# A change to a kernel

A Trainium2 kernel in raw Bass. Each change is traced through the code before it is run; then its result is given, and at the end why.

## The inputs

From the reference program:

~~~python
kernel_name = 'mk_seq_preln_d2_jaxref_r4_9c5523'
~~~

The reference program's inputs, by name, type and shape:

~~~text
L0_attn_x: float32 [16, 512, 256]
L0_attn_Wq: float32 [256, 256]
L0_attn_bq: float32 [256]
L0_attn_Wk: float32 [256, 256]
L0_attn_bk: float32 [256]
L0_attn_Wv: float32 [256, 256]
L0_attn_bv: float32 [256]
L0_attn_Wo: float32 [256, 256]
L0_attn_bo: float32 [256]
L0_ffn_W_r: float32 [256, 256]
L0_ffn_W_k: float32 [256, 256]
L0_ffn_W_v: float32 [256, 256]
L0_ffn_mu_r: float32 [256]
L0_ffn_mu_k: float32 [256]
L1_attn_q_w: float32 [256, 256]
L1_attn_k_w: float32 [256, 256]
L1_attn_v_w: float32 [256, 256]
L1_attn_o_w: float32 [256, 256]
L1_ffn_wf: float32 [256, 256]
L1_ffn_uf: float32 [256, 256]
L1_ffn_bf: float32 [256]
L1_ffn_wi: float32 [256, 256]
L1_ffn_ui: float32 [256, 256]
L1_ffn_bi: float32 [256]
L1_ffn_wc: float32 [256, 256]
L1_ffn_uc: float32 [256, 256]
L1_ffn_bc: float32 [256]
L1_ffn_wo: float32 [256, 256]
L1_ffn_uo: float32 [256, 256]
L1_ffn_bo: float32 [256]
L1_ffn_in_c: float32 [256]
~~~

## The kernel

This version passes the check below.

~~~python
import concourse.bass as bass
from concourse import mybir
from contextlib import ExitStack
TERM = 16
Q_TERMS = (0, 1, 2, 0, 1, 0)
K_TERMS = (0, 0, 0, 1, 1, 2)
ROW_EXTRA = 6 * TERM
ROWS_ALIBI = 6
ROW_MAX = ROW_EXTRA + ROWS_ALIBI
ROWS = ROW_MAX + 2
W_NAMES = ("q0", "k0", "v0", "o0", "fr", "fk", "fv", "q1", "k1", "v1", "o1",
           "wf", "uf", "wi", "ui", "wc", "uc", "wo", "uo")
COL_NAMES = ("bq", "bk", "mu_r", "mu_k", "bf", "bi", "bc", "in_c")
ROW_NAMES = ("bv", "bo", "bo_rnn")
FIRST_WEIGHTS = 3
BEATS = 32
HALF_MAX = 20
LOOP_START = 2
B_TOTAL = 16
DENSE_BANKS = 3
LAST_BUFFERS = 8
def _steps():
    table = [[[] for _ in range(BEATS)] for _ in (0, 1)]
    def put(slot, beat, kind, layer, off, index=0):
        table[slot][beat].append((kind, layer, off, index))
    for slot in (0, 1):
        e_layer, e_off, m_layer, m_off = SLOTS[slot]
        p_layer, p_off, pm_layer, pm_off = SLOTS[1 - slot]
        before = 0 if slot else -1
        put(slot, 2, "back", p_layer, p_off + before, 3)
        for g in range(3):
            put(slot, 8 * g + 11, "back", e_layer, e_off, g)
        put(slot, 0, "maxT", pm_layer, pm_off + before, 1)
        put(slot, HALF_MAX, "maxT", m_layer, m_off, 0)
    put(0, 2, "norm1", 0, 1)
    put(0, 3, "unit1", 0, 1)
    for k in (0, 1):
        put(0, k, "v", 1, -1, k)
        put(0, 3 + k, "onT", 1, -2, k)
        put(0, 5 + k, "proj", 1, -2, k)
        put(0, 6 + k, "nT1", 0, 1, k)
        put(0, 10 + k, "nT4", 1, -2, k)
        put(0, 25 + 2 * k, "zo", 1, -2, k)
    put(0, 6, "norm4", 1, -2)
    put(0, 7, "unit4", 1, -2)
    for k, beat in enumerate((8, 9, 17, 18)):
        put(0, beat, "qk", 0, 1, k)
        put(0, beat + 2, "mid", 0, 1, k)
    for k, beat in enumerate((11, 13, 15, 19, 21, 23)):
        put(0, beat, "gates", 1, -2, k)
        put(0, beat + 1, "gates_end", 1, -2, k)
    put(0, 24, "recur", 1, -2, 0)
    put(0, 25, "recur", 1, -2, 1)
    for k in (0, 1):
        put(1, 3 + k, "onT", 0, 0, k)
        put(1, 5 + k, "proj", 0, 0, k)
        put(1, 8 + 4 * k, "v", 0, 1, k)
        put(1, 10 + k, "nT2", 0, 0, k)
        put(1, 14 + k, "fk", 0, 0, k)
        put(1, 16 + k, "fr", 0, 0, k)
        put(1, 18 + k, "fv", 0, 0, k)
        put(1, 23 + k, "nT3", 0, 0, k)
    put(1, 6, "norm2", 0, 0)
    put(1, 7, "unit2", 0, 0)
    put(1, 12, "mix", 0, 0, 0)
    put(1, 13, "mix", 0, 0, 1)
    put(1, 19, "norm3", 0, 0)
    put(1, 20, "unit3", 0, 0)
    for k in range(4):
        put(1, 25 + k, "qk", 1, 0, k)
        put(1, 27 + k, "mid", 1, 0, k)
    return table
SLOTS = ((0, 0, 1, -1), (1, -1, 0, 1))
BANKED = ("v", "onT", "proj", "nT1", "nT2", "nT3", "nT4", "gates", "zo", "qk", "fk", "fr", "fv", "back", "maxT")
STEPS = _steps()
ORDER = [s for slot in STEPS for beat in slot for s in beat if s[0] in BANKED]
PLACE = {s: n for n, s in enumerate(ORDER)}
assert len(PLACE) == len(ORDER)
IN_TURN = -(-len(ORDER) // DENSE_BANKS) * DENSE_BANKS
ORDER += [None] * (IN_TURN - len(ORDER))
OTHER_EXP = (-2, 1)
OTHER_MAX = (-2, 1)
MAX_COUNTS = (
    (0, 0, 0, 0, 0, 0, 1, 0, 1, 1, 1, 2, 1, 2, 1, 2, 1, 2, 1, 2, 1, 2, 1, 2, 1, 2, 0, 1, 1, 1, 1, 1),
    (1, 1, 1, 1, 1, 2, 1, 0, 0, 1, 1, 2, 0, 0, 1, 2, 2, 2, 1, 0, 0, 1, 0, 1, 1, 2, 2, 2, 1, 1, 1, 0))
assert all(len(c) == BEATS and sum(c) == 32 and sum(c[:HALF_MAX]) >= 16 for c in MAX_COUNTS)
def max_units(slot, beat):
    edge = sum(MAX_COUNTS[slot][:beat])
    units = range(edge, edge + MAX_COUNTS[slot][beat])
    return units[:1], units[1:]
PER_SEQ = dict(x_in=16, res_in=16, bias_added=1, x2_stored=16, x2_in=16, x3_stored=16, zo_stored=16,
               shifted_a=4, shifted=4, square=2, ffn_out=2, keep=1, new=1, state=1)
for _n in "1234":
    PER_SEQ.update({"stats" + _n: 4, "moments" + _n: 4, "eps" + _n: 1, "rstd" + _n: 1, "normed" + _n: 4,
                    f"nT{_n}_full": 2, f"nT{_n}_out": 2})
for _l in "01":
    PER_SEQ.update({k + _l: n for k, n in dict(
        v_full=2, v_out=2, onT_full=2, onT_out=2, proj_full=2, proj_out=2, qk_full=4, qk_high=4, qk_out=4,
        qk_mid=4, qk_low=4, back_full=4, recip=4, back_out=4, maxT_full=2, maxT_out=2, max_high=2, max_low=2,
        av_full=16, av_out=4,
        q_stored=16, k_stored=16, stack_lo=144, stack_hi=144, rows_lo=32, rows_hi=32).items()})
for _l in "01":
    for _b in "ab":
        PER_SEQ.update({k + _b + _l: 32 for k in ("max_full", "max_out", "score_full", "exp_out")})
PER_SEQ.update(gates_full1=6, gates_out1=6, zo_full1=2, zo_out1=2, fk_full0=2, fk_out0=2, fr_full0=2, fr_out0=2,
               fv_full0=2, fv_out0=2)
def freed_by(step):
    kind, layer, _, index = step
    name = kind + "_out" if kind[0] == "n" else f"{kind}_out{layer}"
    signals = [(name, index + 1)]
    if kind == "nT2":
        signals.append(("shifted_a", 2 * index + 2))
    return signals
def sequence_stack_kernel(nc, x, weights, columns, rows, ident_f, ident_b, causal, extra_q, extra_k, out):
    fp32, bf16 = mybir.dt.float32, mybir.dt.bfloat16
    ALU, ACT = mybir.AluOpType, mybir.ActivationFunctionType
    AX_X = mybir.AxisListType.X
    B, S, D = x.shape
    assert B == B_TOTAL
    H, HD = 16, 16
    V_HEAD = HD + 1
    V_ROW = V_HEAD * (H - 1) + 32
    NT = S // 128
    NC = D // 128
    EPS = 1e-5
    SCALE = float(HD) ** -0.5
    parts_dram = [[nc.dram_tensor(f"parts_{n}{layer}", (3, NC * 128, S), bf16, kind="Internal").ap() for n in "qk"]
                  for layer in (0, 1)]
    x2_dram = nc.dram_tensor("x_after_layer0", (B, S, D), fp32, kind="Internal").ap()
    x3_dram = nc.dram_tensor("x_after_attention1", (B, S, D), fp32, kind="Internal").ap()
    zo_dram = nc.dram_tensor("output_gate_input", (B, S, D), fp32, kind="Internal").ap()
    ctx = ExitStack()
    with ctx:
        def sb(name, shape, dt=fp32):
            return ctx.enter_context(nc.sbuf_tensor(name, shape, dt))
        W = sb("W", [128, len(W_NAMES), NC, D])
        col = sb("col", [128, len(COL_NAMES), NC])
        half = sb("half", [128, 2, NC])
        one_minus = sb("one_minus", [128, 2, NC])
        row = sb("row", [128, len(ROW_NAMES), D])
        idf = sb("idf", [128, 128])
        idb = sb("idb", [128, 128], bf16)
        msk = sb("msk", [128, 128], bf16)
        zero_col = sb("zero_col", [128, 1])
        x_sb = sb("x_sb", [128, NT, D])
        xres = [sb("xres0", [128, NT, D]), sb("xres1", [128, NT, D])]
        stat = sb("stat", [128, NT, 6])
        mom = sb("mom", [128, NT, 2])
        var_eps = sb("var_eps", [128, NT])
        minus_half = sb("minus_half", [128, NT])
        rstd = sb("rstd", [128, NT])
        eps = sb("eps", [128, NT])
        credit_cell = sb("credit_cell", [128, 2 + LAST_BUFFERS])
        wait_cell = sb("wait_cell", [128, 2])
        h_sb = sb("h_sb", [128, NT, D])
        on = [sb("on0", [128, NT, D]), sb("on1", [128, NT, D])]
        hT = sb("hT", [128, NC, S + 1])
        hN = sb("hN", [128, NC, S])
        rest = sb("rest", [128, 2, S])
        parts = sb("parts", [128, 2, 3, NC, S], bf16)
        Qs = [sb(f"Qs{n}", [128, H, S], bf16) for n in (0, 1)]
        Ks = [sb(f"Ks{n}", [128, H, S], bf16) for n in (0, 1)]
        V = [sb(f"V{n}", [128, NT, V_ROW]) for n in (0, 1)]
        mx = [sb(f"mx{n}", [128, 2, NT, 8]) for n in (0, 1)]
        mparts = sb("mparts", [128, NT, 2, 8], bf16)
        mT = sb("mT", [16, S], bf16)
        P = sb("P", [128, 2, 4, S])
        oT = sb("oT", [128, S])
        rcp = sb("rcp", [128, NT, 4])
        mix = sb("mix", [128, 2, NC, S])
        act2 = sb("act2", [128, NC, S])
        gate_r = sb("gate_r", [128, NT, D])
        c2 = sb("c2", [128, NC, S])
        SC = ctx.enter_context(nc.psum_tensor("SC", [128, 2, S], fp32))
        MX = ctx.enter_context(nc.psum_tensor("MX", [128, 2, S], fp32))
        AV = ctx.enter_context(nc.psum_tensor("AV", [128, S], fp32))
        DN = ctx.enter_context(nc.psum_tensor("DN", [128, DENSE_BANKS, S], fp32))
        sem = {n: ctx.enter_context(nc.semaphore(n)) for n in PER_SEQ}
        for n in ("consts_in", "weights_in", "state_weights", "memsets", "halves", "state_set", "cu_full", "cu_out",
                  "zsum", "ztanh", "zfinal",
                  *(f"z_{n}{p}" for n in ("in", "stored") for p in range(LAST_BUFFERS))):
            sem[n] = ctx.enter_context(nc.semaphore(n))
        def w(name):
            return W[:, W_NAMES.index(name), :, :]
        def c_(name, c):
            i = COL_NAMES.index(name)
            return col[:, i, c:c + 1]
        credited = ("state", "x3_stored", *(f"z_stored{p}" for p in range(LAST_BUFFERS)))
        class Turn:
            def __init__(self, eng):
                self.eng, self.n, self.i = eng, {}, None
            def done(self, ins, name, by=1):
                self.n[name] = self.n.get(name, 0) + by
                ins.then_inc(sem[name], by)
            def need(self, name, off, n):
                value = self.i * PER_SEQ[name] + (off * PER_SEQ[name] + n + (name in credited))
                if isinstance(value, int):
                    value = min(value, B * PER_SEQ[name] + (name in credited))
                else:
                    assert (LOOP_START + off) * PER_SEQ[name] + n + (name in credited) > 0, name
                if not isinstance(value, int) or value > 0:
                    self.eng.wait_ge(sem[name], value)
            def has(self, off):
                return not isinstance(self.i, int) or 0 <= self.i + off < B
            def steps(self, slot, beat):
                for step in STEPS[slot][beat]:
                    if self.has(step[2]):
                        yield step
            def run(self, body, behind={}):
                for i in range(-1, LOOP_START):
                    self.i = i
                    body()
                    if i in behind:
                        behind[i]()
                self.n = {}
                with self.eng.Fori(LOOP_START, B - 1) as i:
                    self.i = i
                    body()
                for name, n in self.n.items():
                    assert n == PER_SEQ[name], (name, n, PER_SEQ[name])
                for i in (B - 1, B, B + 1):
                    self.i = i
                    body()
        def bank(step):
            return DN[:, PLACE[step] % DENSE_BANKS, :]
        def heads_of_V(layer, k):
            tiles = V[layer][:, 2 * k:2 * k + 2, 0:V_HEAD * H]
            return tiles.rearrange("p t (h d) -> p t h d", d=V_HEAD)[:, :, :, 0:HD]
        def token_tiles(ap):
            return ap.rearrange("p (t d) -> p t d", d=D)
        def dram(ap, i):
            if isinstance(i, int):
                return ap[i].rearrange("(t p) d -> p t d", p=128)
            return ap[bass.ds(i, 1)].rearrange("o (t p) d -> p (o t) d", p=128)
        def gate_in(p):
            return Ks[p // 4][:].rearrange("p h n -> p (h n)").bitcast(fp32)[:, p % 4 * NT * D:(p % 4 + 1) * NT * D]
        def x_last(p):
            return Qs[p // 4][:].rearrange("p h n -> p (h n)").bitcast(fp32)[:, p % 4 * NT * D:(p % 4 + 1) * NT * D]
        block = ctx.enter_context(nc.Block())
        @block.sync
        def _(sp):
            by_feature = weights.rearrange("w (c p) n -> p w c n", p=128)
            for dst, src in ((W[:, 0:FIRST_WEIGHTS], by_feature[:, 0:FIRST_WEIGHTS]),
                             (col[:], columns),
                             (idf[:], ident_f), (idb[:], ident_b), (msk[:], causal),
                             (Qs[0][ROW_EXTRA:ROWS], extra_q[0]), (Qs[1][ROW_EXTRA:ROWS], extra_q[1]),
                             (Ks[0][ROW_EXTRA:ROWS], extra_k), (Ks[1][ROW_EXTRA:ROWS], extra_k)):
                sp.dma_start(dst, src).then_inc(sem["consts_in"], 16)
            for r in range(len(ROW_NAMES)):
                sp.dma_start(row[:, r, :], rows[r:r + 1, :].partition_broadcast(128)).then_inc(sem["consts_in"], 16)
            sp.dma_start(W[:, FIRST_WEIGHTS:], by_feature[:, FIRST_WEIGHTS:]).then_inc(sem["weights_in"], 16)
            t = Turn(sp)
            where = {}
            def at(off):
                return where[off]
            def store_parts(layer, off, sides=(0, 1)):
                for side in sides:
                    t.need(f"qk_low{layer}", off, 2 * side + 2)
                    t.done(sp.dma_start(parts_dram[layer][side].rearrange("t (c p) n -> p t c n", p=128),
                                        parts[:, side]), "qk"[side] + f"_stored{layer}", 16)
            def load_stack(layer, off, hi):
                if hi:
                    for b in "ab":
                        t.need(f"score_full{b}{layer}", off - 1, 32)
                else:
                    t.need(f"q_stored{layer}", off, 16)
                    t.need(f"k_stored{layer}", off, 16)
                heads = slice(8 * hi, 8 * hi + 8)
                for side in (0, 1):
                    src = parts_dram[layer][side]
                    dst = (Qs, Ks)[side][layer]
                    runs = ([(k, p, 1) for k, p in enumerate(K_TERMS)] if side
                            else [(0, 0, 3), (3, 0, 2), (5, 0, 1)])
                    for k, p, m in runs:
                        t.done(sp.dma_start(dst[TERM * k:TERM * (k + m), heads],
                                            src[p:p + m].rearrange("t (d h) n -> (t d) h n", h=H)[:, heads]),
                               ("stack_lo", "stack_hi")[hi] + str(layer), 16)
            def load_max_rows(layer, off, hi):
                t.need(f"maxT_out{layer}", off, hi + 1)
                for part in (0, 1):
                    t.done(sp.dma_start(Qs[layer][ROW_MAX + part:ROW_MAX + part + 1, 8 * hi:8 * hi + 8],
                                        mT[8 * part:8 * part + 8, :]), ("rows_lo", "rows_hi")[hi] + str(layer), 16)
            def load_last(n):
                p = n % LAST_BUFFERS
                sp.dma_start(token_tiles(gate_in(p)), dram(zo_dram, n)).then_inc(sem[f"z_in{p}"], 16)
                sp.dma_start(token_tiles(x_last(p)), dram(x3_dram, n)).then_inc(sem[f"z_in{p}"], 16)
            def first_of_last_pass():
                for b in "ab":
                    for layer in (0, 1):
                        sp.wait_ge(sem[f"score_full{b}{layer}"], 32 * B)
                        sp.wait_ge(sem[f"max_full{b}{layer}"], 32 * B)
                sp.wait_ge(sem["x3_stored"], 16 * LAST_BUFFERS + 1)
                sp.wait_ge(sem["zo_stored"], 16 * LAST_BUFFERS)
                for n in range(LAST_BUFFERS):
                    load_last(n)
            def slot0():
                if t.has(0):
                    load_max_rows(0, 0, 1)
                if t.has(-1):
                    load_stack(1, -1, 1)
                if t.has(0):
                    t.need("x2_stored", -1, 16)
                    t.done(sp.dma_start(xres[0][:], dram(x, at(0))), "res_in", 16)
                if t.has(1):
                    store_parts(0, 1, (0,))
                if t.has(-1):
                    load_max_rows(1, -1, 0)
                if t.has(-2):
                    t.need("proj_out1", -2, 2)
                    t.done(sp.dma_start(dram(x3_dram, at(-2)), xres[1][:]), "x3_stored", 16)
                if t.has(1):
                    store_parts(0, 1, (1,))
                    load_stack(0, 1, 0)
                if t.has(-2):
                    t.need("zo_out1", -2, 2)
                    t.done(sp.dma_start(dram(zo_dram, at(-2)), gate_r[:]), "zo_stored", 16)
            def slot1():
                if t.has(-1):
                    load_max_rows(1, -1, 1)
                if t.has(1):
                    load_stack(0, 1, 1)
                    load_max_rows(0, 1, 0)
                if t.has(-1):
                    t.need("x3_stored", -2, 16)
                    t.done(sp.dma_start(xres[1][:], dram(x2_dram, at(-1))), "x2_in", 16)
                if t.has(0):
                    t.need("normed3", 0, 4)
                    t.done(sp.dma_start(dram(x2_dram, at(0)), xres[0][:]), "x2_stored", 16)
                    store_parts(1, 0)
                    load_stack(1, 0, 0)
            def turn():
                for off in (-2, -1, 0):
                    where[off] = t.i + off if isinstance(t.i, int) else sp.snap(t.i + off)
                if isinstance(t.i, int) and t.i == B + 1:
                    first_of_last_pass()
                slot0()
                slot1()
            t.run(turn)
            sp.wait_ge(sem["x3_stored"], 16 * B + 1)
            sp.wait_ge(sem["zo_stored"], 16 * B)
            for n in range(LAST_BUFFERS, B):
                sp.wait_ge(sem[f"z_stored{n % LAST_BUFFERS}"], 16 * (n // LAST_BUFFERS) + 1)
                load_last(n)
            for p in range(LAST_BUFFERS):
                sp.wait_ge(sem[f"z_stored{p}"], 16 * (B // LAST_BUFFERS) + 1)
        @block.gpsimd
        def _(pool):
            pool.wait_ge(sem["memsets"], N_MEMSETS)
            pool.wait_ge(sem["consts_in"], CONSTS)
            t = Turn(pool)
            def step(kind, layer, off, k):
                if kind[:4] == "norm":
                    n = kind[4]
                    t.need("moments" + n, off, 4)
                    t.done(pool.tensor_tensor(var_eps[:], mom[:, :, 1], eps[:], ALU.add), "eps" + n)
                    t.need("eps" + n, off, 1)
                    t.done(pool.tensor_tensor(rstd[:], var_eps[:], minus_half[:], ALU.pow), "rstd" + n)
                elif kind == "mid":
                    side, c = k // 2, k % 2
                    t.need(f"qk_mid{layer}", off, k + 1)
                    if k == 3:
                        for b in "ab":
                            t.need(f"score_full{b}{layer}", off - 1, 16)
                    t.done(pool.tensor_tensor(parts[:, side, 2, c, :], rest[:, k % 2, :], parts[:, side, 1, c, :],
                                              ALU.subtract), f"qk_low{layer}")
                elif kind == "fk":
                    t.need("fk_out0", off, k + 1)
                    t.done(pool.tensor_tensor(act2[:, k, :], act2[:, k, :], act2[:, k, :], ALU.mult), "square")
            def turn():
                for slot in (0, 1):
                    for beat in range(BEATS):
                        if slot == 0 and beat == 20 and t.has(0):
                            t.need("res_in", 0, 16)
                            for tt in range(NT):
                                ins = pool.tensor_tensor(xres[0][:, tt, :], xres[0][:, tt, :], row[:, 1, :], ALU.add)
                            t.done(ins, "bias_added")
                        for s in t.steps(slot, beat):
                            step(*s)
            t.run(turn)
            pool.wait_ge(sem["cu_out"], 2)
            with pool.Fori(0, B // LAST_BUFFERS) as i:
                for p in range(LAST_BUFFERS):
                    pool.wait_ge(sem[f"z_in{p}"], 32 * i + 32)
                    pool.tensor_tensor(gate_in(p), gate_in(p), h_sb[:].rearrange("p t d -> p (t d)"), ALU.add)\
                        .then_inc(sem["zsum"], 1)
        @block.scalar
        def _(act):
            act.dma_start(x_sb[:], dram(x, 0)).then_inc(sem["x_in"], 16)
            act.wait_ge(sem["memsets"], N_MEMSETS)
            act.wait_ge(sem["consts_in"], CONSTS)
            act.wait_ge(sem["halves"], N_HALVES)
            t = Turn(act)
            def exp_unit(layer, off, u):
                g, kt, pair = u // 8, u // 2 % 4, u % 2
                if u >= 4 and pair == 0:
                    t.need(f"av_full{layer}", off, u // 2 - 1)
                elif pair == 0:
                    t.need(f"av_full{1 - layer}", off + OTHER_EXP[layer], 15 + u // 2)
                n = queries(layer, kt)
                for a in (0, 1):
                    t.need(f"score_full{'ab'[a]}{layer}", off, u + 1)
                    t.done(act.activation(P[:, kt % 2, 2 * pair + a, 0:n], SC[:, a, 0:n], ACT.Exp, scale=SCALE),
                           f"exp_out{'ab'[a]}{layer}")
            def unload(layer, off, g):
                if g:
                    t.need(f"back_full{layer}", off, g)
                else:
                    t.need(f"back_full{1 - layer}", off + OTHER_EXP[layer], 4)
                t.need(f"av_full{layer}", off, 4 * g + 4)
                t.done(act.activation(oT[:], AV[:], ACT.Copy), f"av_out{layer}")
            def step(kind, layer, off, k):
                o = bank((kind, layer, off, k)) if kind in BANKED else None
                both = slice(2 * k, 2 * k + 2)
                if kind in ("onT", "nT1", "nT2", "nT3", "nT4"):
                    tag = str(layer) if kind == "onT" else ""
                    t.need(kind + "_full" + tag, off, k + 1)
                    dst = hN[:, k, :] if kind in ("nT1", "nT3") else hT[:, k, 1:S + 1]
                    t.done(act.activation(dst, o, ACT.Copy), kind + "_out" + tag)
                    if kind == "nT2":
                        for m in (1, 0):
                            t.done(act.activation(mix[:, m, k, :], o, ACT.Copy, scale=c_(("mu_r", "mu_k")[m], k)),
                                   "shifted_a")
                elif kind == "qk":
                    side, c = k // 2, k % 2
                    t.need(f"qk_full{layer}", off, k + 1)
                    bias = c_(("bq", "bk")[side], c) if layer == 0 else zero_col[:]
                    t.done(act.activation(parts[:, side, 0, c, :], o, ACT.Identity, bias=bias), f"qk_high{layer}")
                elif kind == "maxT":
                    t.need(f"maxT_full{layer}", off, k + 1)
                    t.done(act.activation(mT[:], o[0:16, :].bitcast(bf16)[:, 0:S], ACT.Copy), f"maxT_out{layer}")
                elif kind == "v" and layer == 1:
                    t.need("v_full1", off, k + 1)
                    t.done(act.activation(heads_of_V(1, k), o.rearrange("p (t h d) -> p t h d", t=2, d=HD), ACT.Copy),
                           "v_out1")
                elif kind == "mid":
                    t.need(f"qk_out{layer}", off, k + 1)
                    t.done(act.activation(parts[:, k // 2, 1, k % 2, :], rest[:, k % 2, :], ACT.Copy), f"qk_mid{layer}")
                elif kind == "fr":
                    if k == 0:
                        t.need("zo_stored", off - 2, 16)
                    t.need("fr_full0", off, k + 1)
                    t.done(act.activation(gate_r[:, both, :], token_tiles(o), ACT.Tanh, scale=0.5), "fr_out0")
                elif kind == "gates_end":
                    gate, c = k // 2, k % 2
                    o = bank(("gates", layer, off, k))
                    t.need("gates_full1", off, k + 1)
                    dst, bias, scale = ((mix[:, 0, c, :], half[:, 0, c:c + 1], 0.5),
                                        (mix[:, 1, c, :], half[:, 1, c:c + 1], 0.5),
                                        (act2[:, c, :], c_("bc", c), 1.0))[gate]
                    t.done(act.activation(dst, o, ACT.Tanh, bias=bias, scale=scale), "gates_out1")
                elif kind == "zo":
                    t.need("zo_full1", off, k + 1)
                    t.done(act.activation(gate_r[:, both, :], token_tiles(o), ACT.Copy), "zo_out1")
            def turn():
                for slot in (0, 1):
                    e_layer, e_off, _, _ = SLOTS[slot]
                    p_layer, p_off, _, _ = SLOTS[1 - slot]
                    before = 0 if slot else -1
                    if slot == 0 and t.has(0) and t.has(1):
                        t.need("normed1", 0, 4)
                        t.done(act.dma_start(x_sb[:], dram(x, t.i + 1 if isinstance(t.i, int) else act.snap(t.i + 1))),
                               "x_in", 16)
                    for beat in range(BEATS):
                        if t.has(e_off):
                            exp_unit(e_layer, e_off, beat)
                        if beat == 1 and t.has(p_off + before):
                            unload(p_layer, p_off + before, 3)
                        if beat in (9, 17, 25) and t.has(e_off):
                            unload(e_layer, e_off, beat // 8 - 1)
                        for s in t.steps(slot, beat):
                            step(*s)
            t.run(turn)
            with act.Fori(0, B // LAST_BUFFERS) as i:
                numbers = [act.snap(LAST_BUFFERS * i + p) for p in range(LAST_BUFFERS)]
                def store(p):
                    act.wait_ge(sem["zfinal"], LAST_BUFFERS * i + p + 1)
                    act.dma_start(dram(out, numbers[p]), token_tiles(x_last(p))).then_inc(sem[f"z_stored{p}"], 16)
                for p in range(LAST_BUFFERS):
                    act.wait_ge(sem["zsum"], LAST_BUFFERS * i + p + 1)
                    act.activation(gate_in(p), gate_in(p), ACT.Tanh).then_inc(sem["ztanh"], 1)
                    if p:
                        store(p - 1)
                store(LAST_BUFFERS - 1)
        @block.vector
        def _(dve):
            for buf, value in ((hT[:, :, 0:1], 0.0), (zero_col[:], 0.0), (V[0][:], 1.0), (V[1][:], 1.0), (minus_half[:], -0.5), (c2[:], 0.0), (eps[:], EPS)):
                dve.memset(buf, value).then_inc(sem["memsets"], 1)
            for i, n in enumerate(credited[1:]):
                dve.memset(credit_cell[:, i:i + 1], 0.0).then_inc(sem[n], 1)
            dve.wait_ge(sem["memsets"], N_MEMSETS)
            dve.wait_ge(sem["consts_in"], CONSTS)
            i_mu, i_f = COL_NAMES.index("mu_r"), COL_NAMES.index("bf")
            dve.tensor_scalar(one_minus[:], col[:, i_mu:i_mu + 2, :], -1.0, 1.0, ALU.mult, ALU.add).then_inc(sem["halves"], 1)
            dve.tensor_scalar(half[:], col[:, i_f:i_f + 2, :], 0.5, None, ALU.mult).then_inc(sem["halves"], 1)
            for c in range(NC):
                dve.tensor_scalar(c2[:, c, :], c2[:, c, :], c_("in_c", c), 2.0, ALU.add, ALU.mult).then_inc(sem["halves"], 1)
            dve.wait_ge(sem["halves"], N_HALVES)
            dve.memset(credit_cell[:, 1 + LAST_BUFFERS:2 + LAST_BUFFERS], 0.0).then_inc(sem["state"], 1)
            def halve_state_weights():
                dve.wait_ge(sem["weights_in"], 16)
                for name in ("uf", "ui", "uc", "uo"):
                    dve.tensor_scalar(w(name), w(name), 0.5, None, ALU.mult).then_inc(sem["state_weights"], 1)
            t = Turn(dve)
            def stats(n, off, src, tiles):
                for tt in tiles:
                    t.done(dve.bn_stats(stat[:, tt, :], src[:, tt, :]), "stats" + n)
            def moments(n, off):
                t.need("stats" + n, off, 4)
                dve.memset(wait_cell[:, 1:2], 0.0)
                for tt in range(NT):
                    t.done(dve.bn_aggr(mom[:, tt, :], stat[:, tt, :]), "moments" + n)
            def normed(n, off, src):
                t.need("rstd" + n, off, 1)
                for tt in range(NT):
                    t.done(dve.tensor_scalar(h_sb[:, tt, :], src[:, tt, :], mom[:, tt, 0:1], rstd[:, tt:tt + 1],
                                             ALU.subtract, ALU.mult), "normed" + n)
            def max_unit(layer, off, u):
                pair, qt = u // 4, u % 4
                for a in (0, 1):
                    t.need(f"max_full{'ab'[a]}{layer}", off, u + 1)
                    h = 2 * (pair % 4) + a
                    t.done(dve.reduce_max(mx[layer][:, pair // 4, qt, h:h + 1], MX[:, a, 0:keys(layer, qt)], axis=AX_X),
                           f"max_out{'ab'[a]}{layer}")
            def max_parts(layer, off, hi):
                for b in "ab":
                    t.need(f"max_out{b}{layer}", off, 16 * (hi + 1))
                t.done(dve.tensor_scalar(mparts[:, :, 0, :], mx[layer][:, hi], -1.0, None, ALU.mult), f"max_high{layer}")
                t.need(f"max_high{layer}", off, hi + 1)
                t.done(dve.scalar_tensor_tensor(mparts[:, :, 1, :], mx[layer][:, hi], -1.0, mparts[:, :, 0, :],
                                                ALU.mult, ALU.subtract), f"max_low{layer}")
            def step(kind, layer, off, k):
                o = bank((kind, layer, off, k)) if kind in BANKED else None
                both = slice(2 * k, 2 * k + 2)
                if kind == "v" and layer == 0:
                    t.need("v_full0", off, k + 1)
                    for a in (0, 1):
                        ins = dve.tensor_tensor(heads_of_V(0, k)[:, a],
                                                o[:, a * D:(a + 1) * D].rearrange("p (h d) -> p h d", d=HD),
                                                row[:, 0, :].rearrange("p (h d) -> p h d", d=HD), ALU.add)
                    t.done(ins, "v_out0")
                elif kind == "qk":
                    side, c = k // 2, k % 2
                    t.need(f"qk_high{layer}", off, k + 1)
                    if k >= 2:
                        t.need(f"qk_low{layer}", off, k - 1)
                    bias = c_(("bq", "bk")[side], c) if layer == 0 else zero_col[:]
                    t.done(dve.scalar_tensor_tensor(rest[:, k % 2, :], o, bias, parts[:, side, 0, c, :],
                                                    ALU.add, ALU.subtract), f"qk_out{layer}")
                elif kind == "back":
                    t.need(f"back_full{layer}", off, k + 1)
                    if k:
                        t.need(f"back_out{layer}", off, k)
                    else:
                        t.need(f"back_out{1 - layer}", off + OTHER_EXP[layer], 4)
                    back = o.rearrange("p (t h m) -> p t h m", h=4, m=32)
                    t.done(dve.reciprocal(rcp[:], back[:, :, :, HD]), f"recip{layer}")
                    t.need(f"recip{layer}", off, k + 1)
                    t.done(dve.tensor_tensor(
                        on[layer][:, :, 4 * HD * k:4 * HD * (k + 1)].rearrange("p t (h d) -> p t h d", d=HD),
                        back[:, :, :, 0:HD], rcp[:].unsqueeze(3).to_broadcast([128, NT, 4, HD]), ALU.mult),
                        f"back_out{layer}")
                elif kind == "proj":
                    if k == 0:
                        t.need("x2_in", off, 16) if layer else t.need("bias_added", off, 1)
                    t.need(f"proj_full{layer}", off, k + 1)
                    t.done(dve.tensor_tensor(xres[layer][:, both, :], token_tiles(o), xres[layer][:, both, :], ALU.add),
                           f"proj_out{layer}")
                    t.need(f"proj_out{layer}", off, k + 1)
                    stats("24"[layer], off, xres[layer], (2 * k, 2 * k + 1))
                elif kind[:4] == "norm":
                    if kind == "norm1":
                        t.need("x_in", off, 16)
                        stats("1", off, x_sb, range(NT))
                    moments(kind[4], off)
                elif kind[:4] == "unit":
                    normed(kind[4], off, x_sb if kind[4] == "1" else xres[layer])
                elif kind == "mix":
                    t.need("nT2_out", off, 2)
                    t.need("shifted_a", off, 3 + k)
                    m = 1 - k
                    for c in range(NC):
                        t.done(dve.scalar_tensor_tensor(mix[:, m, c, :], hT[:, c, 0:S], one_minus[:, m, c:c + 1],
                                                        mix[:, m, c, :], ALU.mult, ALU.add), "shifted")
                elif kind == "fk":
                    t.need("fk_full0", off, k + 1)
                    t.done(dve.tensor_scalar(act2[:, k, :], o, 0.0, None, ALU.max), "fk_out0")
                elif kind == "fv":
                    t.need("fv_full0", off, k + 1)
                    t.need("fr_out0", off, k + 1)
                    t.done(dve.scalar_tensor_tensor(gate_r[:, both, :], gate_r[:, both, :], 1.0, token_tiles(o),
                                                    ALU.add, ALU.mult), "fv_out0")
                    t.need("fv_out0", off, k + 1)
                    t.done(dve.scalar_tensor_tensor(xres[0][:, both, :], gate_r[:, both, :], 0.5, xres[0][:, both, :],
                                                    ALU.mult, ALU.add), "ffn_out")
                    t.need("ffn_out", off, k + 1)
                    stats("3", off, xres[0], (2 * k, 2 * k + 1))
                elif kind == "recur":
                    if k == 1:
                        t.need("new", off, 1)
                        t.need("keep", off, 1)
                        t.done(dve.scalar_tensor_tensor(c2[:], c2[:], 0.5, act2[:], ALU.mult, ALU.add), "state")
                        return
                    t.need("gates_out1", off, 6)
                    t.done(dve.scalar_tensor_tensor(c2[:], mix[:, 0], 1.0, c2[:], ALU.add, ALU.mult), "keep")
                    t.done(dve.scalar_tensor_tensor(act2[:], mix[:, 1], 1.0, act2[:], ALU.add, ALU.mult), "new")
            def turn():
                for slot in (0, 1):
                    e_layer, e_off, m_layer, m_off = SLOTS[slot]
                    p_layer, p_off, pm_layer, pm_off = SLOTS[1 - slot]
                    before = 0 if slot else -1
                    for beat in range(BEATS):
                        if beat == 0 and t.has(pm_off + before):
                            max_parts(pm_layer, pm_off + before, 1)
                        if beat == HALF_MAX and t.has(m_off):
                            max_parts(m_layer, m_off, 0)
                        first, second = max_units(slot, beat)
                        if t.has(m_off):
                            for u in first:
                                max_unit(m_layer, m_off, u)
                        if beat:
                            for s in t.steps(slot, beat - 1):
                                step(*s)
                        if t.has(m_off):
                            for u in second:
                                max_unit(m_layer, m_off, u)
                    for s in t.steps(slot, BEATS - 1):
                        step(*s)
            t.run(turn, {-1: halve_state_weights})
            for i in range(2):
                dve.wait_ge(sem["cu_full"], i + 1)
                for a in (0, 1):
                    ins = dve.tensor_tensor(h_sb[:, 2 * i + a, :], DN[:, i, a * D:(a + 1) * D], row[:, 2, :], ALU.add)
                ins.then_inc(sem["cu_out"], 1)
            with dve.Fori(0, B // LAST_BUFFERS) as i:
                for p in range(LAST_BUFFERS):
                    dve.wait_ge(sem["ztanh"], LAST_BUFFERS * i + p + 1)
                    dve.tensor_tensor(x_last(p), x_last(p), gate_in(p), ALU.add).then_inc(sem["zfinal"], 1)
        @block.tensor
        def _(pe):
            pe.wait_ge(sem["memsets"], N_MEMSETS)
            pe.wait_ge(sem["consts_in"], CONSTS)
            pe.wait_ge(sem["halves"], N_HALVES)
            t = Turn(pe)
            def take_bank(step):
                n = PLACE[step]
                for back in range(DENSE_BANKS, 2 * IN_TURN, DENSE_BANKS):
                    turns, at = divmod(n - back, IN_TURN)
                    old = ORDER[at]
                    if old is not None and t.has(old[2] + turns):
                        for name, count in freed_by(old):
                            t.need(name, old[2] + turns, count)
                        break
                return bank(step)
            def transposes(o, src, c):
                for tt in range(NT):
                    ins = pe.transpose(o[:, 128 * tt:128 * tt + 128], src[:, tt, 128 * c:128 * c + 128], idf[:])
                return ins
            def features(o, name, c, rhs, start=True, stop=True):
                for kc in range(NC):
                    ins = pe.matmul(o, w(name)[:, kc, 128 * c:128 * c + 128], rhs(kc),
                                    start=start and kc == 0, stop=stop and kc == NC - 1)
                return ins
            def tokens(o, name, i, lhs):
                for a in (0, 1):
                    for kc in range(NC):
                        ins = pe.matmul(o[:, a * D:(a + 1) * D], lhs(kc, slice(128 * (2 * i + a), 128 * (2 * i + a) + 128)),
                                        w(name)[:, kc, :], start=kc == 0, stop=kc == NC - 1)
                return ins
            def hT_all(kc):
                return hT[:, kc, 1:S + 1]
            def hN_all(kc):
                return hN[:, kc, :]
            def hN_tile(kc, tile):
                return hN[:, kc, tile]
            def hT_tile(kc, tile):
                return hT[:, kc, 1 + tile.start:1 + tile.stop]
            def step(kind, layer, off, k):
                L = str(layer)
                if kind == "gates_end":
                    t.need("nT4_out", off, 2)
                    t.done(features(bank(("gates", layer, off, k)), "w" + "fic"[k // 2], k % 2, hT_all, start=False),
                           "gates_full1")
                if kind not in BANKED:
                    return
                o = take_bank((kind, layer, off, k))
                if kind[:2] == "nT":
                    t.need("normed" + kind[2], off, 4)
                    t.done(transposes(o, h_sb, k), kind + "_full")
                elif kind == "onT":
                    t.need("back_out" + L, off, 2 * k + 2)
                    t.done(transposes(o, on[layer], k), "onT_full" + L)
                elif kind == "proj":
                    t.need("onT_out" + L, off, 2)
                    t.done(tokens(o, "o" + L, k, hT_tile), "proj_full" + L)
                elif kind == "qk":
                    t.need(("nT1_out", "nT3_out")[layer], off, 2)
                    t.done(features(o, "qk"[k // 2] + L, k % 2, hN_all), "qk_full" + L)
                elif kind == "v":
                    t.done(tokens(o, "v" + L, k, hN_tile), "v_full" + L)
                elif kind == "fk":
                    t.need("shifted", off, 2)
                    t.done(features(o, "fk", k, lambda kc: mix[:, 1, kc, :]), "fk_full0")
                elif kind == "fr":
                    t.need("shifted", off, 4)
                    t.done(tokens(o, "fr", k, lambda kc, tile: mix[:, 0, kc, tile]), "fr_full0")
                elif kind == "fv":
                    t.need("square", off, 2)
                    t.done(tokens(o, "fv", k, lambda kc, tile: act2[:, kc, tile]), "fv_full0")
                elif kind == "gates":
                    t.need("state", off - 1, 1)
                    features(o, "u" + "fic"[k // 2], k % 2, lambda kc: c2[:, kc, :], stop=False)
                elif kind == "zo":
                    t.done(tokens(o, "wo", k, hT_tile), "zo_full1")
                elif kind == "maxT":
                    t.need("max_low" + L, off, k + 1)
                    for tt in range(NT):
                        ins = pe.transpose(o[0:16, :].bitcast(bf16)[:, 128 * tt:128 * tt + 128],
                                           mparts[:, tt].rearrange("p a h -> p (a h)"), idb[:])
                    t.done(ins, "maxT_full" + L)
                elif kind == "back":
                    t.need("av_out" + L, off, k + 1)
                    for tt in range(NT):
                        ins = pe.transpose(o[:, 128 * tt:128 * tt + 128], oT[:, 128 * tt:128 * tt + 128], idf[:])
                    t.done(ins, "back_full" + L)
            def max_scores(layer, off, u, a):
                pair, qt = u // 4, u % 4
                if u == a == 0:
                    t.need(f"stack_lo{layer}", off, 144)
                if u == 16 and a == 0:
                    t.need(f"stack_hi{layer}", off, 144)
                if u:
                    t.need(f"max_out{'ab'[a]}{layer}", off, u)
                else:
                    t.need(f"max_out{'ab'[a]}{1 - layer}", off + OTHER_MAX[layer], 32)
                n = keys(layer, qt)
                K = ROW_MAX if layer else ROW_EXTRA
                h = 2 * pair + a
                ins = pe.matmul(MX[:, a, 0:n], Qs[layer][0:K, h, 128 * qt:128 * qt + 128], Ks[layer][0:K, h, 0:n],
                                start=True, stop=layer == 0)
                if layer == 1:
                    ins = pe.matmul(MX[:, a, n - 128:n], idb[:], msk[:], start=False, stop=True)
                t.done(ins, f"max_full{'ab'[a]}{layer}")
            def exp_scores(layer, off, u, a):
                g, kt, pair = u // 8, u // 2 % 4, u % 2
                if u in (0, 16) and a == 0:
                    t.need(f"rows_{'hi' if u else 'lo'}{layer}", off, 32)
                if u:
                    t.need(f"exp_out{'ab'[a]}{layer}", off, u)
                else:
                    t.need(f"exp_out{'ab'[a]}{1 - layer}", off + OTHER_EXP[layer], 32)
                n = queries(layer, kt)
                h = 4 * g + 2 * pair + a
                ins = pe.matmul(SC[:, a, 0:n], Ks[layer][0:ROWS, h, 128 * kt:128 * kt + 128],
                                Qs[layer][0:ROWS, h, S - n:S], start=True, stop=layer == 0)
                if layer == 1:
                    ins = pe.matmul(SC[:, a, 0:128], msk[:], idb[:], start=False, stop=True)
                t.done(ins, f"score_full{'ab'[a]}{layer}")
            def with_values(layer, off, m):
                g, kt = m // 4, m % 4
                for b in "ab":
                    t.need(f"exp_out{b}{layer}", off, 2 * m + 2)
                if g and kt == 0:
                    t.need(f"av_out{layer}", off, g)
                elif kt == 0:
                    t.need(f"av_out{1 - layer}", off + OTHER_EXP[layer], 4)
                n = queries(layer, kt)
                for j in range(4):
                    ins = pe.matmul(AV[32 * j:32 * j + 32, S - n:S], V[layer][:, kt, V_HEAD * (4 * g + j):V_HEAD * (4 * g + j) + 32],
                                    P[:, kt % 2, j, 0:n], start=kt == 0, stop=kt == NT - 1)
                t.done(ins, f"av_full{layer}")
            def turn():
                for slot in (0, 1):
                    e_layer, e_off, m_layer, m_off = SLOTS[slot]
                    p_layer, p_off, _, _ = SLOTS[1 - slot]
                    before = 0 if slot else -1
                    for beat in range(BEATS):
                        first, second = max_units(slot, beat)
                        for a in (0, 1):
                            if t.has(e_off):
                                exp_scores(e_layer, e_off, beat, a)
                        if beat == 0 and t.has(p_off + before):
                            with_values(p_layer, p_off + before, 15)
                        if beat and beat % 2 == 0 and t.has(e_off):
                            with_values(e_layer, e_off, beat // 2 - 1)
                        if t.has(m_off):
                            for u in first:
                                for a in (0, 1):
                                    max_scores(m_layer, m_off, u, a)
                        for s in t.steps(slot, beat):
                            step(*s)
                        if t.has(m_off):
                            for u in second:
                                for a in (0, 1):
                                    max_scores(m_layer, m_off, u, a)
            t.run(turn, {-1: lambda: pe.wait_ge(sem["weights_in"], 16),
                         1: lambda: pe.wait_ge(sem["state_weights"], 4)})
            pe.wait_ge(sem["state"], B + 1)
            pe.wait_ge(sem["zo_out1"], 2 * B)
            for i in range(2):
                tokens(DN[:, i, :], "uo", i, lambda kc, tile: c2[:, kc, tile]).then_inc(sem["cu_full"], 1)
N_MEMSETS = 7
N_HALVES = 4
CONSTS = 16 * 12
def queries(layer, kt):
    return 512 - 128 * kt if layer else 512
def keys(layer, qt):
    return 128 * (qt + 1) if layer else 512
def _split(a, dtype):
    import numpy as np
    parts = []
    for _ in range(3):
        p = a.astype(dtype)
        parts.append(p)
        a = a - p.astype(np.float64)
    return parts
def _constants():
    import numpy as np
    bf = mybir.dt.np(mybir.dt.bfloat16)
    H, S = 16, 512
    ratio = 2.0 ** (-8.0 / H)
    slopes = np.array([ratio ** (i + 1) for i in range(H)], np.float32).astype(np.float64)
    line = 4.0 * slopes[:, None] * np.arange(S)[None, :]
    n = ROWS - ROW_EXTRA
    q = np.zeros((2, n, H, S), bf)
    k = np.zeros((n, H, S), bf)
    for i, (kp, qp) in enumerate(zip(_split(line, bf), _split(-line, bf))):
        q[1, i], k[i] = 1.0, kp
        q[1, 3 + i], k[3 + i] = qp, 1.0
    k[ROWS_ALIBI:] = 1.0
    causal = np.where(np.arange(128)[None, :] > np.arange(128)[:, None], -1e30, 0.0).astype(bf)
    return dict(ident_f=np.eye(128, dtype=np.float32), ident_b=np.eye(128).astype(bf), causal=causal,
                extra_q=q, extra_k=k)
def kernel(**inputs):
    import numpy as np
    import concourse.bacc as bacc
    from concourse.bass_utils import run_bass_kernel_spmd
    a = {n: np.asarray(v) for n, v in inputs.items()}
    d_major = np.arange(256).reshape(16, 16).T.reshape(-1)
    weights = np.stack([
        a["L0_attn_Wq"][:, d_major], a["L0_attn_Wk"][:, d_major], a["L0_attn_Wv"], a["L0_attn_Wo"],
        a["L0_ffn_W_r"].T, a["L0_ffn_W_k"].T, a["L0_ffn_W_v"].T,
        a["L1_attn_q_w"][:, d_major], a["L1_attn_k_w"][:, d_major], a["L1_attn_v_w"], a["L1_attn_o_w"],
        a["L1_ffn_wf"].T, a["L1_ffn_uf"].T, a["L1_ffn_wi"].T, a["L1_ffn_ui"].T,
        a["L1_ffn_wc"].T, a["L1_ffn_uc"].T, a["L1_ffn_wo"].T, a["L1_ffn_uo"].T])
    columns = np.stack([a["L0_attn_bq"][d_major], a["L0_attn_bk"][d_major], a["L0_ffn_mu_r"], a["L0_ffn_mu_k"],
                        a["L1_ffn_bf"], a["L1_ffn_bi"], a["L1_ffn_bc"], a["L1_ffn_in_c"]])
    columns = columns.reshape(len(COL_NAMES), 2, 128).transpose(2, 0, 1)
    rows = np.stack([a["L0_attn_bv"], a["L0_attn_bo"], a["L1_ffn_bo"]])
    arrays = dict(x=a["L0_attn_x"], weights=weights, columns=columns, rows=rows, **_constants())
    arrays = {n: np.ascontiguousarray(v) for n, v in arrays.items()}
    nc = bacc.Bacc("TRN2", target_bir_lowering=False, num_devices=1)
    args = [nc.dram_tensor(n, v.shape, mybir.dt.from_np(v.dtype), kind="ExternalInput").ap()
            for n, v in arrays.items()]
    out = nc.dram_tensor("out", arrays["x"].shape, mybir.dt.float32, kind="ExternalOutput").ap()
    sequence_stack_kernel(nc, *args, out)
    result = run_bass_kernel_spmd(nc, [arrays], core_ids=[0])
    return result.results[0]["out"]
~~~

## The check

Each version is built for the chip and then run in the instruction-level simulator with its race detector on. The run must end, and the outputs must be finite and agree with the reference within bounds. A version can fail by a data race, a semaphore race, a deadlock, NaN or inf, wrong values, a read of memory that it has not written, or a refusal by the build. The simulator fills memory that was never written with NaN and refuses most reads of bytes that still belong to an earlier tile.

## Change 1, to the kernel above

~~~diff
--- before.py
+++ after.py
@@ -177,7 +177,7 @@
         DN = ctx.enter_context(nc.psum_tensor("DN", [128, DENSE_BANKS, S], fp32))
         sem = {n: ctx.enter_context(nc.semaphore(n)) for n in PER_SEQ}
         for n in ("consts_in", "weights_in", "state_weights", "memsets", "halves", "state_set", "cu_full", "cu_out",
-                  "zsum", "ztanh", "zfinal",
+                  "zsum0", "zsum1", "ztanh", "zfinal",
                   *(f"z_{n}{p}" for n in ("in", "stored") for p in range(LAST_BUFFERS))):
             sem[n] = ctx.enter_context(nc.semaphore(n))
         def w(name):
@@ -379,10 +379,10 @@
             t.run(turn)
             pool.wait_ge(sem["cu_out"], 2)
             with pool.Fori(0, B // LAST_BUFFERS) as i:
-                for p in range(LAST_BUFFERS):
+                for p in range(0, LAST_BUFFERS, 2):
                     pool.wait_ge(sem[f"z_in{p}"], 32 * i + 32)
                     pool.tensor_tensor(gate_in(p), gate_in(p), h_sb[:].rearrange("p t d -> p (t d)"), ALU.add)\
-                        .then_inc(sem["zsum"], 1)
+                        .then_inc(sem["zsum0"], 1)
         @block.scalar
         def _(act):
             act.dma_start(x_sb[:], dram(x, 0)).then_inc(sem["x_in"], 16)
@@ -476,7 +476,7 @@
                     act.wait_ge(sem["zfinal"], LAST_BUFFERS * i + p + 1)
                     act.dma_start(dram(out, numbers[p]), token_tiles(x_last(p))).then_inc(sem[f"z_stored{p}"], 16)
                 for p in range(LAST_BUFFERS):
-                    act.wait_ge(sem["zsum"], LAST_BUFFERS * i + p + 1)
+                    act.wait_ge(sem[f"zsum{p % 2}"], LAST_BUFFERS // 2 * i + p // 2 + 1)
                     act.activation(gate_in(p), gate_in(p), ACT.Tanh).then_inc(sem["ztanh"], 1)
                     if p:
                         store(p - 1)
@@ -632,9 +632,17 @@
                     ins = dve.tensor_tensor(h_sb[:, 2 * i + a, :], DN[:, i, a * D:(a + 1) * D], row[:, 2, :], ALU.add)
                 ins.then_inc(sem["cu_out"], 1)
             with dve.Fori(0, B // LAST_BUFFERS) as i:
-                for p in range(LAST_BUFFERS):
+                def last_sum(p):
                     dve.wait_ge(sem["ztanh"], LAST_BUFFERS * i + p + 1)
                     dve.tensor_tensor(x_last(p), x_last(p), gate_in(p), ALU.add).then_inc(sem["zfinal"], 1)
+                for p in range(LAST_BUFFERS):
+                    if p % 2:
+                        dve.wait_ge(sem[f"z_in{p}"], 32 * i + 32)
+                        dve.tensor_tensor(gate_in(p), gate_in(p), h_sb[:].rearrange("p t d -> p (t d)"), ALU.add)\
+                            .then_inc(sem["zsum1"], 1)
+                    if p:
+                        last_sum(p - 1)
+                last_sum(LAST_BUFFERS - 1)
         @block.tensor
         def _(pe):
             pe.wait_ge(sem["memsets"], N_MEMSETS)
~~~

### Trace

1. The hunks, in order.
   - Semaphore list: `"zsum"` becomes `"zsum0", "zsum1"`.
   - GpSimd tail: `range(0, LAST_BUFFERS, 2)`, so only gate_in(0), (2), (4), (6) are summed there, incrementing zsum0.
   - ScalarE tail: the wait becomes `zsum{p % 2}` at `LAST_BUFFERS // 2 * i + p // 2 + 1`.
   - VectorE tail: odd p gets a new add, gate_in(p) + h_sb into gate_in(p), behind `z_in{p}`, incrementing zsum1. The old final add becomes `last_sum(p)`, delayed by one trip.

2. Semaphore names and number. PER_SEQ gives 14 + 28 + 52 + 16 + 10 = 120 names. The extra list had 8 + 3 + 16 = 27 and now has 28, so 148 in all. The Trainium skill's overview gives 256 per NeuronCore. No line still says `sem["zsum"]`: the GpSimd and ScalarE uses were both renamed.

3. ScalarE counts.
   - For i = 0, p = 0 waits zsum0 >= 1, p = 1 waits zsum1 >= 1, p = 2 waits zsum0 >= 2, and p = 7 waits zsum1 >= 4.
   - For i = 1, p = 0 waits zsum0 >= 5 and p = 7 waits zsum1 >= 8.
   - GpSimd increments zsum0 four times a trip, in the order 0, 2, 4, 6. VectorE increments zsum1 four times a trip, in the order 1, 3, 5, 7.
   - Each value therefore names one increment, and each semaphore has one incrementing engine. No wait can be met by a different add.

4. Can the delayed order lock up?
   - VectorE at i = 0 does nothing at p = 0.
   - At p = 1 it waits z_in1 >= 32, adds and makes zsum1 = 1, then last_sum(0) waits ztanh >= 1.
   - That tanh needs zsum0 >= 1, which comes from GpSimd after cu_out >= 2 and z_in0 >= 32. Both cu_out increments are already issued by VectorE before its loop.
   - ScalarE p = 1 needs zsum1 >= 1, already given, then makes ztanh = 2. Its store(0) needs zfinal >= 1, which last_sum(0) gives.
   - At p = 2, last_sum(1) needs ztanh >= 2. At p = 3, VectorE adds first (z_in3), then last_sum(2) needs ztanh >= 3, which needs zsum0 >= 2 from GpSimd.
   - At the end, last_sum(7) needs ztanh >= 8, and zsum1 = 4 was reached in the p = 7 trip.
   - For i = 1, the p = 1 add waits z_in1 >= 64. The sync engine issues load 9 after z_stored1 >= 17, from store(1) of the first trip. All of those increments lie behind finished work, so there is no cycle.

5. Memory of gate_in and x_last.
   - gate_in(1) lies in Ks[0]. Its loads are issued after `score_full` and `max_full` reach 32 * B, and the new add waits for both loads (2 x 16 = 32).
   - The tanh on gate_in(1) waits zsum1, and last_sum(1) waits ztanh >= 2, so the VectorE write, ScalarE rewrite and VectorE read are chained.
   - x_last(0) is loaded under z_in0, which GpSimd waits on. The chain zsum0, ztanh carries that to VectorE.
   - Reloading gate_in(1) for n = 9 waits z_stored1, after zfinal, after the reads. These bytes are ordered.

6. Operand legality. gate_in(p) is fp32, 128 partitions by NT * D = 1024 columns, and h_sb flattens to the same 1024. Both start at partition 0 in SBUF, so the different-quadrant hang the skill describes does not arise. The form is the one GpSimd used, and VectorE can run it.

7. What orders the new read of h_sb with its writer? The writer sits just above on the same engine:
   `ins = dve.tensor_tensor(h_sb[:, 2 * i + a, :], DN[:, i, a * D:(a + 1) * D], row[:, 2, :], ALU.add)`, with `ins.then_inc(sem["cu_out"], 1)`.
   - Four instructions write h_sb tiles 0 to 3, and cu_out reaches 2 on completion of the last.
   - The only wait on cu_out is `pool.wait_ge(sem["cu_out"], 2)`, in the GpSimd stream. While GpSimd did every add, that wait covered every reader of h_sb.
   - VectorE has no wait on cu_out.

8. Could another wait cover it indirectly?
   - Between the tile-3 write and the p = 1 add, the VectorE stream holds the loop start and `dve.wait_ge(sem["z_in1"], 32)`, in the form `z_in{p}`.
   - z_in1 is raised by two DMAs issued in `first_of_last_pass`. The sync engine waits there on score_full, max_full, x3_stored and zo_stored, and none of them follows cu_out. Those loads can land before the final tokens matmul has even run.
   - last_sum(0), whose ztanh wait does descend from cu_out >= 2 (through GpSimd and zsum0), comes after the p = 1 add. It orders p = 3, 5, 7 and the second trip, but not the first add.

9. Does program order on VectorE suffice? The Trainium skill's VectorE page says the DRAIN does not make a same-engine read after write safe: with no semaphore between two consecutive operations, the tail of the tile the previous one wrote was read stale. That is exactly this layout: tile 3 is the last thing written, and the next VectorE engine instruction reads all four tiles. The rest of the kernel waits on itself in such places: `t.need(f"recip{layer}", off, k + 1)`, `t.need(f"proj_out{layer}", off, k + 1)` before stats, `t.need(f"max_high{layer}", off, hi + 1)`. Here nothing corresponds. The write of h_sb and its read by the p = 1 add at i = 0 are unordered.

10. Other h_sb accesses. GpSimd and VectorE now both read h_sb, which is harmless as neither writes it afterwards. SBUF port contention between the two affects time only.

11. Weighing. Semaphore counts, progress, operand rules and the gate_in chain all hold. One fault remains, present on every schedule because no wait exists: the first odd add reads h_sb behind VectorE's own unfinished writes. The arithmetic may well come out right if the simulator executes in order, but the race detector should report the pair. Forecast: a data race on h_sb at p = 1 of the first trip.

Verdict before the run: it fails with a data race (chance of passing: 5 in 100).

### Result

The version failed with a data race.

~~~text
RaceCondition: Single-core race (core 0)
READ(h_sb) without proper synchronization with prior op WRITE(h_sb) which is DVE instruction #3754, but this READ is only synchronized with DVE instructions through #3753.
Prior Instruction I-4723 : DVE TensorTensor wait:S[cu_full]>=1 out=[dt.float32@h_sb_set:[[1024, 128], [1, 256]]] in=[dt.float32@DN_set:[[1536, 128], [1, 256]], dt.float32@row_set+512:[[768, 128], [1, 256]]] op=AluOpType.add 
Current Instruction I-4738 : DVE TensorTensor wait:S[z_in1]>=R[DVE_tmp_4735] out=[dt.float32@Ks0_set+1024:[[4096, 128], [1, 1024]]] in=[dt.float32@Ks0_set+1024:[[4096, 128], [1, 1024]], dt.float32@h_sb_set:[[1024, 128], [1, 1024]]] op=AluOpType.add  update:S[zsum1]++1
~~~

## Trying a fix

Steps 7 to 9 found it. I-4723, DVE instruction #3754, writes the first quarter of h_sb after `cu_full` reaches 1; I-4738, the new add with `zsum1`, waits only on `z_in1`, leaving VectorE synchronized through #3753. VectorE needs its own wait for `cu_out` at 2.

~~~diff
--- before.py
+++ after.py
@@ -632,4 +632,5 @@
                     ins = dve.tensor_tensor(h_sb[:, 2 * i + a, :], DN[:, i, a * D:(a + 1) * D], row[:, 2, :], ALU.add)
                 ins.then_inc(sem["cu_out"], 1)
+            dve.wait_ge(sem["cu_out"], 2)
             with dve.Fori(0, B // LAST_BUFFERS) as i:
                 def last_sum(p):
~~~

The wait stands after both increments of `cu_out` and before the loop, so it covers all four writes of h_sb for every odd add in both trips. It is the same count on which GpSimd relies. The increments precede it on VectorE and need only `cu_full`, so no cycle arises. The `zsum0`, `zsum1` and buffer chains recount cleanly; a hidden second fault is the small risk left. Chance of passing: 95 in 100.

The patched version passed the check.

The pass confirms that the fault is gone and that no second one lay behind it in the simulator; the patched version was not run on a chip. The wait cures the fault and keeps the whole change, since the odd adds stay on VectorE. It gives up only the overlap of the first odd add with the unfinished `h_sb` writes. Directly before that add would also do.

## Why change 1 failed

In the check, a VectorE read of bytes that an earlier VectorE instruction wrote needs a wait or an explicit drain, since queue order does not settle it; the Trainium skill's VectorE page says that the DRAIN does not make a same-engine read after write safe. Before the change every reader of the final `h_sb` was on GpSimd, behind `pool.wait_ge(sem["cu_out"], 2)`.

Harm on a chip was not run and is unclear. The page measures stale reads of a tail right after its write and says one intervening operation removes them. Tile 0 has three later writes between. Tile 3 has none, but the add reads 768 columns before reaching it.

The trace in hindsight. Step 7 decided it, finding that VectorE never waits on cu_out, and step 8 closed the indirect route through z_in1.

Step 9 is false in "That is exactly this layout". The page's reader copies only the tail of the tile just written; here the add reads 1024 columns from tile 0 on and reaches tile 3 after 768. The write that the message names is that of tile 0, with three VectorE adds after it, and the page says one intervening operation removes the staleness. Its general rule still stands.

The counts recheck: 148 semaphores, zsum values 5 and 8, z_in1 at 64, z_stored1 at 17. The pass of the patched version bears out steps 3 to 5 on counts, progress and buffers in the simulator.

To carry over. When a reader is moved from another engine onto the engine that wrote its operand, check that the wait which guarded the old reader, another wait that is met only once the write has completed, or an explicit drain, stands in the new stream between the write and the first read; VectorE program order is none of these.
